# Pacing of the gather refills against the scatter-adds on the GpSimd queue of a GNN message-passing kernel

A Trainium2 kernel in raw Bass, reviewed for correctness before it was run.

## The reference

~~~python
import numpy as np
import jax
import jax.numpy as jnp
def _softmax(x, axis=-1):
    return jax.nn.softmax(x, axis=axis)
def _gelu(x):
    return jax.nn.gelu(x, approximate=True)
def _silu(x):
    return jax.nn.silu(x)
def _sigmoid(x):
    return jax.nn.sigmoid(x)
def _layernorm(x, axis=-1, eps=1e-05):
    m = jnp.mean(x, axis=axis, keepdims=True)
    v = jnp.var(x, axis=axis, keepdims=True)
    return (x - m) / jnp.sqrt(v + eps)
def _scatter_add(tgt, idx, src, axis=0):
    return tgt.at[idx].add(src)
def _segment_sum(src, seg, n):
    return jax.ops.segment_sum(src, seg, n)
kernel_name = 'mk_gnn_preln_d1_gnn_r64_dbebd1'
def setup_inputs(seed: int=0):
    np.random.seed(seed)
    _w = jnp.asarray
    def _rec_inputs():
        import jax
        import jax.numpy as jnp
        _gk = jax.random.key(seed)
        x = -8.776e-05 + 1 * jax.random.normal(jax.random.fold_in(_gk, 1), (50000, 512), jnp.float32)
        src = jax.random.randint(jax.random.fold_in(_gk, 2), (12500,), 0, 50000, jnp.int32)
        dst = jnp.minimum((50000 * jax.random.uniform(jax.random.fold_in(_gk, 3), (12500,)) ** 2.0).astype(jnp.int32), 49999)
        _o = jnp.argsort(dst, stable=True)
        src = src[_o]
        dst = dst[_o]
        return (x, src, dst)
    x, src, dst = _rec_inputs()
    def _L0_gnn_setup():
        import jax, jax.numpy as jnp
        import numpy as np
        N_NODES = 10000
        N_EDGES = 2500
        D_FEAT = 512
        OUT_CH = 512
        key = jax.random.key(seed)
        k1, k2, k3, k4 = jax.random.split(key, 4)
        x = jax.random.normal(k1, (N_NODES, D_FEAT), dtype=jnp.float32)
        edge_index = jax.random.randint(k2, (N_EDGES, 2), 0, N_NODES, dtype=jnp.int64)
        W = jax.random.normal(k3, (OUT_CH, 2 * D_FEAT), dtype=jnp.float32) / np.sqrt(2 * D_FEAT)
        b = jax.random.normal(k4, (OUT_CH,), dtype=jnp.float32) * 0.01
        return {'x': x, 'edge_index': edge_index, 'num_local_nodes': N_NODES, 'W': W, 'b': b}
    _L0_gnn_all = _L0_gnn_setup()
    _L0_gnn_in = {k: v for k, v in _L0_gnn_all.items() if k in ('W', 'b')}
    del _L0_gnn_all
    return {'x': x, 'src': src, 'dst': dst, 'L0_gnn_W': _L0_gnn_in['W'], 'L0_gnn_b': _L0_gnn_in['b']}
def reference(x, src, dst, L0_gnn_W, L0_gnn_b):
    import jax
    import jax.numpy as jnp
    def _L0_gnn_ref(x, edge_index, num_local_nodes, W, b):
        import jax, jax.numpy as jnp
        import numpy as np
        N_NODES = 10000
        N_EDGES = 2500
        D_FEAT = 512
        OUT_CH = 512
        src = edge_index[:, 0]
        tgt = edge_index[:, 1]
        x_i = x[src]
        x_j = x[tgt]
        x_ij = jnp.concatenate([x_i, x_j], axis=1)
        m_ij = jax.nn.relu(x_ij @ W.T + b)
        out = jax.ops.segment_sum(m_ij, src, num_segments=num_local_nodes)
        return out
    edge_index_t = jnp.stack([src, dst], axis=1)
    h = jnp.maximum(_layernorm(x, axis=-1), 0.0)
    x = x + _L0_gnn_ref(h, edge_index_t, 50000, L0_gnn_W, L0_gnn_b)
    return x
_drawn_inputs = setup_inputs
def setup_inputs(seed=0):
    import zlib
    import numpy as np
    out = dict(_drawn_inputs(seed))
    spreads = {}
    factors = {'L0_gnn_b': 8.0}
    for name, (base, spread) in spreads.items():
        noise = np.random.default_rng([zlib.crc32(name.encode()), seed]).standard_normal(out[name].shape)
        drawn = base * np.exp(spread * noise) if base else spread * noise
        out[name] = jnp.asarray(drawn.astype(out[name].dtype))
    for name, factor in factors.items():
        out[name] = (out[name] * factor).astype(out[name].dtype)
    return out
~~~

## The kernel before

This version passed the check below.

~~~python
import concourse.bass as bass
from concourse import mybir
from contextlib import ExitStack
def gnn_message_passing_kernel(
    nc: bass.Bass,
    x: bass.AP,
    node_cols: bass.AP,
    src_rows: bass.AP,
    w_chunks: bass.AP,
    bias: bass.AP,
    out: bass.AP,
):
    F32 = mybir.dt.float32
    F32R = mybir.dt.float32r
    I32 = mybir.dt.int32
    ALU = mybir.AluOpType
    ACT = mybir.ActivationFunctionType
    P = 128
    N, D = x.shape
    TILES = node_cols.shape[1] // 2
    OUT = bias.shape[1]
    SIDES = 2
    KD = D // P
    K = SIDES * KD
    EPS = 1e-5
    TRIPLES = 12
    FIRST3 = TILES - 2 - 3 * TRIPLES
    GROUPS = ([(f, 2) for f in range(0, FIRST3, 2)] + [(f, 3) for f in range(FIRST3, TILES - 2, 3)]
              + [(TILES - 2, 2)])
    W_LOADS = 4
    W_FIRST = 2
    XS = 8
    RAMP = 4
    RING = 52
    FIRST_ADD = 56
    ROWS = 4
    LANES = 32
    COPY_RUNS = 16
    COPY_ROWS = COPY_RUNS * 25
    COPIES = N // COPY_ROWS
    COPY_SLOTS = 5
    COPY_AHEAD = 3
    SMALL_ROUNDS = 2
    SMALL_PIECE = 5 * D * 4
    assert N % COPY_ROWS == 0 and COPIES % COPY_SLOTS == 0 and TILES % 8 == 2 and RING % 8 == 4 and OUT == D and D == 512
    assert FIRST_ADD <= RING + 4 <= TILES - 12 and FIRST3 >= RING + 4 and FIRST3 % 2 == 0 and TRIPLES % 2 == 0
    ctx = ExitStack()
    with ctx:
        def sb(name, shape, dt):
            return ctx.enter_context(nc.sbuf_tensor(name, shape, dt))
        def ps(name, shape):
            return ctx.enter_context(nc.psum_tensor(name, shape, F32))
        def sem(name):
            return ctx.enter_context(nc.semaphore(name))
        w_hi = sb("w_hi", [P, K, OUT], F32R)
        w_lo = sb("w_lo", [P, K, OUT], F32R)
        bias_bc = sb("bias_bc", [P, OUT], F32)
        node_i = sb("node_i", [P, 2 * TILES], I32)
        src_f = sb("src_f", [P, TILES], F32)
        spare_i = sb("spare_i", [P, 3], I32)
        spare_f = sb("spare_f", [P, 3], F32)
        to_spare = sb("to_spare", [P, TILES], F32)
        identity = sb("identity", [P, P], F32)
        earlier = sb("earlier", [P, 3 * P], F32)
        eps = sb("eps", [P, 1], F32)
        warm = sb("warm", [P, 1], F32)
        add_i = sb("add_i", [P, TILES], I32)
        xg = sb("xg", [P, XS, SIDES, D], F32)
        stats = sb("stats", [P, 2, SIDES, 6], F32)
        mean_var = sb("mean_var", [P, 2, SIDES, 2], F32)
        std = sb("std", [P, 2, SIDES], F32)
        rough = sb("rough", [P, 2, SIDES], F32)
        newton = sb("newton", [P, 2, 3, SIDES], F32)
        rstd = sb("rstd", [P, 2, SIDES], F32)
        neg_mean = sb("neg_mean", [P, 2, SIDES], F32)
        ht_hi = sb("ht_hi", [P, 2, SIDES, KD * P], F32R)
        ht_lo = sb("ht_lo", [P, 2, SIDES, KD * P], F32R)
        row_lanes = sb("row_lanes", [P, ROWS, 2 * P], I32)
        src_row = sb("src_row", [P, 3 * P], I32)
        same = sb("same", [P, 6, P], F32R)
        found = sb("found", [P, 3 * P], F32)
        count = sb("count", [P, 2], F32)
        move = sb("move", [P, 2], F32)
        zb = sb("zb", [P, OUT], F32)
        m_hi = sb("m_hi", [P, 3, OUT], F32R)
        m_lo = sb("m_lo", [P, 3, OUT], F32R)
        ring = sb("ring", [P, RING, OUT], F32)
        ht_ps = [[ps(f"ht_ps{b}{s}", [P, KD * P]) for s in range(SIDES)] for b in range(2)]
        z_ps = [ps(f"z_ps{b}", [P, OUT]) for b in range(2)]
        agg_ps = [ps(f"agg_ps{b}", [P, OUT]) for b in range(2)]
        nodes_loaded = sem("nodes_loaded")
        w_loaded = [sem(f"w_loaded{n}") for n in range(W_LOADS)]
        bias_loaded = sem("bias_loaded")
        copied = [sem(f"copied{j}") for j in range(COPY_SLOTS)]
        consts = sem("consts")
        eps_made = sem("eps_made")
        spare_made = sem("spare_made")
        x_arrived = [sem(f"x_arrived{b}") for b in range(XS)]
        first_arrived = [sem(f"first_arrived{s}") for s in range(SIDES)]
        first_mean = sem("first_mean")
        first_std = sem("first_std")
        first_rstd = sem("first_rstd")
        lanes_made = sem("lanes_made")
        row_arrived = [sem(f"row_arrived{b}") for b in range(ROWS)]
        row_spread = sem("row_spread")
        scattered = sem("scattered")
        src_cast = sem("src_cast")
        w_hi_ready = sem("w_hi_ready")
        w_lo_ready = sem("w_lo_ready")
        stats_done = sem("stats_done")
        var_ready = sem("var_ready")
        std_ready = sem("std_ready")
        rstd_done = sem("rstd_done")
        mean_ready = sem("mean_ready")
        centred = sem("centred")
        h_ready = sem("h_ready")
        transposed = sem("transposed")
        hi_ready = sem("hi_ready")
        lo_ready = sem("lo_ready")
        mm_done = sem("mm_done")
        biased = sem("biased")
        mhi_ready = sem("mhi_ready")
        mlo_ready = sem("mlo_ready")
        same_ready = sem("same_ready")
        counted = sem("counted")
        moved = sem("moved")
        add_ready = sem("add_ready")
        agg_done = sem("agg_done")
        ring_filled = sem("ring_filled")
        last_filled = sem("last_filled")
        def place(t, b):
            if not isinstance(t, int) or t < FIRST3:
                return b, t - b, 2
            if t >= TILES - 2:
                return 1 - b, t - b, 2
            pos = (t - FIRST3) % 3
            return pos, t - pos, 3
        def sums_before(t, b):
            pos, first, size = place(t, b)
            if isinstance(t, int) and first == 0:
                return 0
            last = place(first - 1, 1)[2] if isinstance(t, int) else 2
            return first - last + min(pos + 1, last)
        block = ctx.enter_context(nc.Block(no_gpsimd_drain=True))
        @block.sync
        def _(sp):
            sp.dma_start(node_i[:, :], node_cols).then_inc(nodes_loaded, 16)
            w_of = w_chunks.rearrange("p (k o) -> p k o", o=OUT)
            for n in range(W_LOADS):
                if n == 2:
                    for side in range(SIDES):
                        sp.wait_ge(first_arrived[side], 16)
                ks = slice(n * K // W_LOADS, (n + 1) * K // W_LOADS)
                sp.dma_start(ring[:, ks, :], w_of[:, ks, :]).then_inc(w_loaded[n], 16)
            sp.dma_start(bias_bc[:, :], bias.to_broadcast([P, OUT])).then_inc(bias_loaded, 16)
            out_runs = out[0:N, :].rearrange("(c a b) d -> c a (b d)", a=COPY_RUNS, c=COPIES)
            x_runs = x.rearrange("(c a b) d -> c a (b d)", a=COPY_RUNS, c=COPIES)
            rounds = COPIES // COPY_SLOTS
            def copy(n, j, piece=None):
                if j >= COPY_AHEAD:
                    sp.wait_ge(copied[j - COPY_AHEAD], 16 * (n + 1))
                elif not (isinstance(n, int) and n == 0):
                    sp.wait_ge(copied[j - COPY_AHEAD + COPY_SLOTS], 16 * n)
                sp.dma_start(out_runs[COPY_SLOTS * n + j], x_runs[COPY_SLOTS * n + j], max_dma_last_dim=piece
                             ).then_inc(copied[j], 16)
            for n in range(SMALL_ROUNDS):
                for j in range(COPY_SLOTS):
                    copy(n, j, SMALL_PIECE)
            with sp.Fori(SMALL_ROUNDS, rounds) as n:
                for j in range(COPY_SLOTS):
                    copy(n, j)
            sp.wait_ge(scattered, 16 * TILES)
        @block.gpsimd
        def _(pool):
            def gather_side(t, s):
                b = t % XS
                if s == 0 and t >= RAMP:
                    pool.wait_ge(transposed, SIDES * (max(t - XS, (t - RAMP + 1) // 2) + 1))
                if t == 0 and s == 0:
                    pool.wait_ge(nodes_loaded, 16)
                column = s * TILES + t
                nc.gpsimd.indirect_dma_start(
                    out=xg[:, b, s, :], out_offset=None, in_=x,
                    in_offset=bass.IndirectOffsetOnAxis(ap=node_i[:, column:column + 1], axis=0),
                    bounds_check=last_node, oob_is_err=False
                ).then_inc(first_arrived[s] if t == 0 else x_arrived[b], 16)
            def add(group):
                first, size = GROUPS[group]
                if group == 0:
                    for j in range(COPY_SLOTS):
                        pool.wait_ge(copied[j], 16 * (COPIES // COPY_SLOTS))
                else:
                    pool.wait_ge(scattered, 16 * first)
                if group < len(GROUPS) - 1:
                    pool.wait_ge(add_ready, first + size)
                for t in range(first, first + size):
                    if group == len(GROUPS) - 1:
                        pool.wait_ge(add_ready, t + 1)
                    if t == TILES - 1:
                        pool.wait_ge(last_filled, 1)
                    else:
                        pool.wait_ge(ring_filled, t + 1)
                    nc.gpsimd.indirect_dma_start(
                        out=out, out_offset=bass.IndirectOffsetOnAxis(ap=add_i[:, t:t + 1], axis=0),
                        in_=ring[:, t % RING, :], in_offset=None, bounds_check=last_row,
                        compute_op=ALU.add).then_inc(scattered, 16)
            nc.gpsimd.memset(row_lanes[:, :, :], 0).then_inc(lanes_made, 1)
            last_node = pool.to_reg(N - 1)
            last_row = pool.to_reg(N + 3 * P - 1)
            nc.gpsimd.iota(spare_i[:, :], pattern=[[P, 3]], base=N, channel_multiplier=1).then_inc(spare_made, 1)
            nc.gpsimd.memset(eps[:, :], EPS).then_inc(eps_made, 1)
            pool.wait_ge(consts, 2)
            nc.gpsimd.affine_select(out=identity[:, :], in_=identity[:, :], compare_op=ALU.not_equal, fill=1.0,
                                    base=0, pattern=[[-1, P]], channel_multiplier=1).then_inc(consts, 1)
            nc.gpsimd.affine_select(out=earlier[:, 2 * P:], in_=earlier[:, 2 * P:], compare_op=ALU.is_gt,
                                    fill=0.0, base=0, pattern=[[-1, P]], channel_multiplier=1
                                    ).then_inc(consts, 1)
            for t in range(FIRST_ADD):
                for s in range(SIDES):
                    gather_side(t, s)
            gathered = SIDES * FIRST_ADD
            for group, (first, size) in enumerate(GROUPS):
                add(group)
                if size == 3:
                    wanted = gathered + 3
                else:
                    wanted = SIDES * FIRST_ADD + 2 + min(group, 2) + group * 17 // 8
                while gathered < min(wanted, SIDES * TILES):
                    gather_side(gathered // SIDES, gathered % SIDES)
                    gathered += 1
        @block.vector
        def _(dve):
            def statistics(t, m):
                b = m % 2
                dve.wait_ge(x_arrived[m], 4 * (t - m) + (0 if m == 0 else 32))
                for s in range(SIDES):
                    nc.vector.bn_stats(stats[:, b, s, :], xg[:, m, s, :]).then_inc(stats_done, 1)
            def aggregate(t, b):
                if isinstance(t, int):
                    dve.wait_ge(stats_done, SIDES * (t + 1))
                for s in range(SIDES):
                    nc.vector.bn_aggr(mean_var[:, b, s, :], stats[:, b, s, :]).then_inc(var_ready, 1)
                dve.wait_ge(var_ready, SIDES * (t + 1))
                nc.vector.tensor_scalar(neg_mean[:, b, :], mean_var[:, b, :, 0], -1.0, None, ALU.mult
                                        ).then_inc(mean_ready, 1)
            def scales(t, b):
                dve.wait_ge(std_ready, t + 1)
                nc.vector.reciprocal(rough[:, b, :], std[:, b, :]).then_inc(rstd_done, 1)
                dve.wait_ge(rstd_done, 5 * t + 1)
                nc.vector.scalar_tensor_tensor(out=newton[:, b, 0, :], in0=mean_var[:, b, :, 1], scalar=EPS,
                                               in1=rough[:, b, :], op0=ALU.add, op1=ALU.mult
                                               ).then_inc(rstd_done, 1)
                dve.wait_ge(rstd_done, 5 * t + 2)
                nc.vector.tensor_tensor(newton[:, b, 1, :], newton[:, b, 0, :], rough[:, b, :], ALU.mult
                                        ).then_inc(rstd_done, 1)
                dve.wait_ge(rstd_done, 5 * t + 3)
                nc.vector.tensor_scalar(newton[:, b, 2, :], newton[:, b, 1, :], -0.5, 1.5, ALU.mult, ALU.add
                                        ).then_inc(rstd_done, 1)
                dve.wait_ge(rstd_done, 5 * t + 4)
                nc.vector.tensor_tensor(rstd[:, b, :], newton[:, b, 2, :], rough[:, b, :], ALU.mult
                                        ).then_inc(rstd_done, 1)
            def low_parts(t, b):
                for s in range(SIDES):
                    dve.wait_ge(hi_ready, SIDES * t + s + 1)
                    nc.vector.tensor_tensor(ht_lo[:, b, s, :], ht_ps[b][s][:, :], ht_hi[:, b, s, :].bitcast(F32),
                                            ALU.subtract).then_inc(lo_ready, 1)
            def add_bias(t, b):
                dve.wait_ge(mm_done, t + 1)
                if not isinstance(t, int):
                    dve.wait_ge(stats_done, SIDES * (t + 4))
                nc.vector.tensor_tensor(zb[:, :], z_ps[b][:, :], bias_bc[:, :], ALU.add).then_inc(biased, 1)
            def same_source(t, m):
                b = m % 2
                pos, first, size = place(t, b)
                if size == 3:
                    if b == 0 or pos == 0:
                        dve.wait_ge(row_arrived[m // 2], 2 * (t - m) + 16)
                    nc.vector.stream_shuffle(src_row[:, pos * P:(pos + 1) * P], row_lanes[:, m // 2, b * P:(b + 1) * P],
                                             [0] * LANES).then_inc(row_spread, 1)
                    dve.wait_ge(row_spread, t + 1)
                elif isinstance(t, int) and t == TILES - 2:
                    dve.wait_ge(row_arrived[m // 2], 2 * (t - m) + 16)
                    for half in range(2):
                        nc.vector.stream_shuffle(src_row[:, half * P:(half + 1) * P],
                                                 row_lanes[:, m // 2, (1 - half) * P:(2 - half) * P], [0] * LANES
                                                 ).then_inc(row_spread, 1)
                    dve.wait_ge(row_spread, t + 2)
                elif b == 0:
                    dve.wait_ge(row_arrived[m // 2], 2 * (t - m) + 16)
                    nc.vector.stream_shuffle(src_row[:, 0:2 * P], row_lanes[:, m // 2, :], [0] * LANES
                                             ).then_inc(row_spread, 2)
                    dve.wait_ge(row_spread, t + 2)
                if not (isinstance(t, int) and t < 2):
                    dve.wait_ge(agg_done, sums_before(t, b))
                width = (pos + 1) * P
                block = pos * (pos + 1) // 2
                row = src_row[:, 0:width]
                mine = src_f[:, bass.ds(t, 1)]
                nc.vector.tensor_scalar(same[:, block:block + pos + 1, :].rearrange("p a j -> p (a j)"), row, mine,
                                        None, ALU.is_equal).then_inc(same_ready, 1)
                nc.vector.scalar_tensor_tensor(out=found[:, 0:width], in0=row, scalar=mine,
                                               in1=earlier[:, 3 * P - width:], op0=ALU.is_equal, op1=ALU.mult,
                                               accum_out=count[:, b:b + 1]).then_inc(counted, 1)
            def lanes(t, b):
                dve.wait_ge(counted, t + 1)
                nc.vector.scalar_tensor_tensor(out=move[:, b:b + 1], in0=count[:, b:b + 1], scalar=0.5,
                                               in1=to_spare[:, bass.ds(t, 1)], op0=ALU.is_gt, op1=ALU.mult
                                               ).then_inc(moved, 1)
                dve.wait_ge(moved, t + 1)
                nc.vector.tensor_tensor(add_i[:, bass.ds(t, 1)], move[:, b:b + 1], src_f[:, bass.ds(t, 1)],
                                        ALU.add).then_inc(add_ready, 1)
            def message_low(t, b):
                pos = place(t, b)[0]
                dve.wait_ge(mhi_ready, t + 1)
                nc.vector.scalar_tensor_tensor(out=m_lo[:, pos, :], in0=zb[:, :], scalar=0.0,
                                               in1=m_hi[:, pos, :].bitcast(F32), op0=ALU.max, op1=ALU.subtract
                                               ).then_inc(mlo_ready, 1)
            def step(s, m):
                b = m % 2
                def has(d):
                    return not isinstance(s, int) or 0 <= s + d < TILES
                if has(2):
                    statistics(s + 2, (m + 2) % XS)
                if has(-1):
                    add_bias(s - 1, 1 - b)
                if has(2):
                    aggregate(s + 2, b)
                if has(-1):
                    same_source(s - 1, (m - 1) % XS)
                if isinstance(s, int) and s == 0:
                    low_parts(1, 1)
                if has(2):
                    scales(s + 2, b)
                if has(1) and not (isinstance(s, int) and s == 0):
                    low_parts(s + 1, 1 - b)
                if has(-1):
                    message_low(s - 1, 1 - b)
                    lanes(s - 1, 1 - b)
            nc.vector.memset(identity[:, :], 0.0).then_inc(consts, 1)
            nc.vector.memset(earlier[:, :], 1.0).then_inc(consts, 1)
            dve.wait_ge(nodes_loaded, 16)
            dve.wait_ge(spare_made, 1)
            nc.vector.tensor_copy(src_f[:, :], node_i[:, 0:TILES]).then_inc(src_cast, 1)
            nc.vector.tensor_copy(spare_f[:, :], spare_i[:, :]).then_inc(src_cast, 1)
            dve.wait_ge(src_cast, 2)
            for b in range(2):
                nc.vector.scalar_tensor_tensor(out=to_spare[:, b:FIRST3:2], in0=src_f[:, b:FIRST3:2], scalar=-1.0,
                                               in1=spare_f[:, b:b + 1].to_broadcast([P, FIRST3 // 2]),
                                               op0=ALU.mult, op1=ALU.add).then_inc(src_cast, 1)
            for b in range(3):
                nc.vector.scalar_tensor_tensor(out=to_spare[:, FIRST3 + b:TILES - 2:3],
                                               in0=src_f[:, FIRST3 + b:TILES - 2:3], scalar=-1.0,
                                               in1=spare_f[:, b:b + 1].to_broadcast([P, TRIPLES]),
                                               op0=ALU.mult, op1=ALU.add).then_inc(src_cast, 1)
            nc.vector.scalar_tensor_tensor(out=to_spare[:, TILES - 2:], in0=src_f[:, TILES - 2:], scalar=-1.0,
                                           in1=spare_f[:, 0:2], op0=ALU.mult, op1=ALU.add).then_inc(src_cast, 1)
            def w_low_parts(first, end):
                for k in range(first, end):
                    dve.wait_ge(w_hi_ready, k + 1)
                    nc.vector.tensor_tensor(w_lo[:, k, :], ring[:, k, :], w_hi[:, k, :].bitcast(F32),
                                            ALU.subtract).then_inc(w_lo_ready, 1)
            def first_moments(s, mean_sem):
                dve.wait_ge(first_arrived[s], 16)
                nc.vector.bn_stats(stats[:, 0, s, :], xg[:, 0, s, :]).then_inc(stats_done, 1)
                dve.wait_ge(stats_done, s + 1)
                nc.vector.bn_aggr(mean_var[:, 0, s, :], stats[:, 0, s, :]).then_inc(var_ready, 1)
                dve.wait_ge(var_ready, s + 1)
                nc.vector.tensor_scalar(neg_mean[:, 0, s:s + 1], mean_var[:, 0, s, 0:1], -1.0, None, ALU.mult
                                        ).then_inc(mean_sem, 1)
            def first_scale(s, std_sem, rstd_sem):
                near = rough[:, 0, s:s + 1]
                dve.wait_ge(std_sem, 1)
                nc.vector.reciprocal(near, std[:, 0, s:s + 1]).then_inc(rstd_sem, 1)
                dve.wait_ge(rstd_sem, 1)
                nc.vector.scalar_tensor_tensor(out=newton[:, 0, 0, s:s + 1], in0=mean_var[:, 0, s, 1:2], scalar=EPS,
                                               in1=near, op0=ALU.add, op1=ALU.mult).then_inc(rstd_sem, 1)
                dve.wait_ge(rstd_sem, 2)
                nc.vector.tensor_tensor(newton[:, 0, 1, s:s + 1], newton[:, 0, 0, s:s + 1], near, ALU.mult
                                        ).then_inc(rstd_sem, 1)
                dve.wait_ge(rstd_sem, 3)
                nc.vector.tensor_scalar(newton[:, 0, 2, s:s + 1], newton[:, 0, 1, s:s + 1], -0.5, 1.5, ALU.mult,
                                        ALU.add).then_inc(rstd_sem, 1)
                dve.wait_ge(rstd_sem, 4)
                nc.vector.tensor_tensor(rstd[:, 0, s:s + 1], newton[:, 0, 2, s:s + 1], near, ALU.mult
                                        ).then_inc(rstd_sem, 1)
            def first_low_part(s):
                dve.wait_ge(hi_ready, s + 1)
                nc.vector.tensor_tensor(ht_lo[:, 0, s, :], ht_ps[0][s][:, :], ht_hi[:, 0, s, :].bitcast(F32),
                                        ALU.subtract).then_inc(lo_ready, 1)
            w_low_parts(0, W_FIRST)
            first_moments(0, first_mean)
            first_scale(0, first_std, first_rstd)
            first_moments(1, mean_ready)
            first_scale(1, std_ready, rstd_done)
            first_low_part(0)
            w_low_parts(W_FIRST, KD)
            first_low_part(1)
            statistics(1, 1)
            aggregate(1, 1)
            w_low_parts(KD, K)
            scales(1, 1)
            dve.wait_ge(bias_loaded, 16)
            dve.wait_ge(consts, 4)
            dve.wait_ge(src_cast, 8)
            for s in range(0, 3):
                step(s, s)
            rounds = (FIRST3 - 2) // XS
            with dve.Fori(3, 3 + XS * (rounds - 1) + 1, XS) as s:
                for d in range(XS):
                    step(s + d, (3 + d) % XS)
            for s in range(3 + XS * rounds, TILES + 1):
                step(s, s % XS)
            dve.wait_ge(agg_done, TILES)
            nc.vector.tensor_copy(ring[:, (TILES - 1) % RING, :], agg_ps[0][:, :]).then_inc(last_filled, 1)
        @block.scalar
        def _(act):
            def load_row(t, slot):
                act.dma_start(row_lanes[0::LANES, slot, :],
                              src_rows[0:1, bass.ds(t * P, 2 * P)].to_broadcast([P // LANES, 2 * P])
                              ).then_inc(row_arrived[slot], 16)
            def w_high_parts(first, end):
                for k in range(first, end):
                    if k % (K // W_LOADS) == 0:
                        act.wait_ge(w_loaded[k // (K // W_LOADS)], 16)
                    nc.scalar.copy(w_hi[:, k, :], ring[:, k, :]).then_inc(w_hi_ready, 1)
            def high_parts(t, b):
                for s in range(SIDES):
                    act.wait_ge(transposed, SIDES * t + s + 1)
                    if s == 0 and not (isinstance(t, int) and t < 2):
                        act.wait_ge(mm_done, t - 1)
                    nc.scalar.copy(ht_hi[:, b, s, :], ht_ps[b][s][:, :]).then_inc(hi_ready, 1)
            def centre(t, m):
                b = m % 2
                act.wait_ge(mean_ready, t + 1)
                for s in range(SIDES):
                    nc.scalar.activation(xg[:, m, s, :], xg[:, m, s, :], ACT.Relu, bias=neg_mean[:, b, s:s + 1]
                                         ).then_inc(centred, 1)
            def divide(t, m):
                b = m % 2
                act.wait_ge(rstd_done, 5 * (t + 1))
                for s in range(SIDES):
                    act.wait_ge(centred, SIDES * t + s + 1)
                    nc.scalar.activation(xg[:, m, s, :], xg[:, m, s, :], ACT.Copy, scale=rstd[:, b, s:s + 1]
                                         ).then_inc(h_ready, 1)
            def deviation(t, b):
                act.wait_ge(var_ready, SIDES * (t + 1))
                nc.scalar.activation(std[:, b, :], mean_var[:, b, :, 1], ACT.Sqrt, bias=eps[:, :]
                                     ).then_inc(std_ready, 1)
            def message_high(t, b):
                act.wait_ge(biased, t + 1)
                if not (isinstance(t, int) and t < 2):
                    act.wait_ge(agg_done, sums_before(t, b))
                nc.scalar.activation(m_hi[:, place(t, b)[0], :], zb[:, :], ACT.Relu).then_inc(mhi_ready, 1)
            def store_sum(t, bank, again):
                act.wait_ge(agg_done, t + 1)
                slot = t - RING if again else t
                nc.scalar.copy(ring[:, bass.ds(slot, 1), :].rearrange("p a o -> p (a o)"), agg_ps[bank][:, :]
                               ).then_inc(ring_filled, 1)
            def store_pair(t, again):
                if again:
                    act.wait_ge(scattered, 16 * (t - RING) + 32)
                for b in range(2):
                    store_sum(t + b, b, again)
            def step(s, m, again=False):
                b = m % 2
                def has(d):
                    return not isinstance(s, int) or 0 <= s + d < TILES
                triple = isinstance(s, int) and FIRST3 <= s - 4 < TILES - 2 and (s - 4 - FIRST3) % 3 == 0
                if triple:
                    act.wait_ge(scattered, 16 * (s - 1 - RING))
                    store_sum(s - 4, 0, True)
                    store_sum(s - 3, 1, True)
                    if s == TILES - 1:
                        store_sum(s - 2, 0, True)
                if has(1):
                    high_parts(s + 1, 1 - b)
                if has(-1):
                    message_high(s - 1, 1 - b)
                if has(2):
                    deviation(s + 2, b)
                    centre(s + 2, (m + 2) % XS)
                if triple and s < TILES - 1:
                    store_sum(s - 2, 0, True)
                if b and has(-3) and place(s - 3, 0)[2] == 2:
                    store_pair(s - 3, again)
                if b and has(-3) and has(2 * ROWS - 2):
                    act.wait_ge(counted, s - 1)
                    load_row(s + 2 * ROWS - 3, (m - 3) % XS // 2)
                if has(2):
                    divide(s + 2, (m + 2) % XS)
            act.wait_ge(lanes_made, 1)
            for pair in range(ROWS):
                load_row(2 * pair, pair)
            act.wait_ge(eps_made, 1)
            nc.scalar.activation(warm[:, :], eps[:, :], ACT.Sqrt)
            w_high_parts(0, W_FIRST)
            def first_centre(s, mean_sem, std_sem):
                act.wait_ge(var_ready, s + 1)
                nc.scalar.activation(std[:, 0, s:s + 1], mean_var[:, 0, s, 1:2], ACT.Sqrt, bias=eps[:, :]
                                     ).then_inc(std_sem, 1)
                act.wait_ge(mean_sem, 1)
                nc.scalar.activation(xg[:, 0, s, :], xg[:, 0, s, :], ACT.Relu, bias=neg_mean[:, 0, s:s + 1]
                                     ).then_inc(centred, 1)
            def first_divide(s, rstd_sem):
                act.wait_ge(rstd_sem, 5)
                act.wait_ge(centred, s + 1)
                nc.scalar.activation(xg[:, 0, s, :], xg[:, 0, s, :], ACT.Copy, scale=rstd[:, 0, s:s + 1]
                                     ).then_inc(h_ready, 1)
            def first_high_part(s):
                act.wait_ge(transposed, s + 1)
                nc.scalar.copy(ht_hi[:, 0, s, :], ht_ps[0][s][:, :]).then_inc(hi_ready, 1)
            first_centre(0, first_mean, first_std)
            first_divide(0, first_rstd)
            first_centre(1, mean_ready, std_ready)
            first_high_part(0)
            first_divide(1, rstd_done)
            w_high_parts(W_FIRST, KD)
            first_high_part(1)
            w_high_parts(KD, K)
            deviation(1, 1)
            centre(1, 1)
            divide(1, 1)
            for s in range(0, 3):
                step(s, s)
            with act.Fori(3, RING - XS, XS) as s:
                for d in range(XS):
                    step(s + d, (3 + d) % XS)
            for s in range(RING - 1, RING + 3):
                step(s, s % XS)
            rounds = (FIRST3 - RING - 2) // XS
            if rounds:
                with act.Fori(RING + 3, RING + 3 + XS * (rounds - 1) + 1, XS) as s:
                    for d in range(XS):
                        step(s + d, (RING + 3 + d) % XS, again=True)
            for s in range(RING + 3 + XS * rounds, TILES):
                step(s, s % XS, again=True)
            act.wait_ge(scattered, 16 * (TILES - RING))
            store_sum(TILES - 2, 1, True)
            step(TILES, TILES % XS, again=True)
        @block.tensor
        def _(pe):
            def transposes(t, m):
                b = m % 2
                for s in range(SIDES):
                    pe.wait_ge(h_ready, SIDES * t + s + 1)
                    if not (isinstance(t, int) and t < 2):
                        pe.wait_ge(lo_ready, SIDES * (t - 2) + s + 1)
                    for k in range(KD):
                        last = nc.tensor.transpose(ht_ps[b][s][:, k * P:(k + 1) * P],
                                                   xg[:, m, s, k * P:(k + 1) * P], identity[:, :])
                    last.then_inc(transposed, 1)
            def products(t, b, sides=(0, 1)):
                if not (isinstance(t, int) and t < 2):
                    pe.wait_ge(biased, t - 1)
                for s in sides:
                    pe.wait_ge(lo_ready, SIDES * t + s + 1)
                    for k in range(KD):
                        if isinstance(t, int) and t == 0:
                            pe.wait_ge(w_lo_ready, s * KD + k + 1)
                        hi = ht_hi[:, b, s, k * P:(k + 1) * P]
                        lo = ht_lo[:, b, s, k * P:(k + 1) * P]
                        c = s * KD + k
                        nc.tensor.matmul(z_ps[b][:, :], hi, w_hi[:, c, :], start=(c == 0), stop=False)
                        nc.tensor.matmul(z_ps[b][:, :], hi, w_lo[:, c, :], start=False, stop=False)
                        last = nc.tensor.matmul(z_ps[b][:, :], lo, w_hi[:, c, :], start=False, stop=(c == K - 1))
                if sides[-1] == 1:
                    last.then_inc(mm_done, 1)
            def sum_of(bank, terms):
                for n, (blk, pos) in enumerate(terms):
                    nc.tensor.matmul(agg_ps[bank][:, :], same[:, blk, :], m_hi[:, pos, :], start=(n == 0), stop=False)
                    last = nc.tensor.matmul(agg_ps[bank][:, :], same[:, blk, :], m_lo[:, pos, :], start=False,
                                            stop=(n == len(terms) - 1))
                last.then_inc(agg_done, 1)
            def sums_of_pair(t):
                pe.wait_ge(same_ready, t + 2)
                if not isinstance(t, int) or t >= 2:
                    pe.wait_ge(ring_filled, t)
                pe.wait_ge(mlo_ready, t + 2)
                sum_of(0, ((0, 0), (1, 1)))
                sum_of(1, ((2, 1),))
            def first_sums_of_triple(t):
                pe.wait_ge(same_ready, t + 3)
                pe.wait_ge(ring_filled, t)
                pe.wait_ge(mlo_ready, t + 3)
                sum_of(0, ((0, 0), (1, 1), (3, 2)))
                sum_of(1, ((2, 1), (4, 2)))
            def last_sum_of_triple(t):
                pe.wait_ge(ring_filled, t + 1)
                sum_of(0, ((5, 2),))
            def first_of_last_pair(t):
                pe.wait_ge(same_ready, t + 1)
                pe.wait_ge(ring_filled, t)
                pe.wait_ge(mlo_ready, t + 1)
                sum_of(1, ((2, 1),))
                nc.tensor.matmul(agg_ps[0][:, :], same[:, 1, :], m_hi[:, 1, :], start=True, stop=False)
                nc.tensor.matmul(agg_ps[0][:, :], same[:, 1, :], m_lo[:, 1, :], start=False, stop=False)
            def second_of_last_pair(t):
                pe.wait_ge(same_ready, t + 1)
                pe.wait_ge(mhi_ready, t + 1)
                nc.tensor.matmul(agg_ps[0][:, :], same[:, 0, :], m_hi[:, 0, :], start=False, stop=False)
                pe.wait_ge(mlo_ready, t + 1)
                nc.tensor.matmul(agg_ps[0][:, :], same[:, 0, :], m_lo[:, 0, :], start=False, stop=True
                                 ).then_inc(agg_done, 1)
            def step(s, m, pair=None, triple=None, rest=None):
                b = m % 2
                def has(d):
                    return not isinstance(s, int) or 0 <= s + d < TILES
                if has(1):
                    transposes(s + 1, (m + 1) % XS)
                if rest:
                    last_sum_of_triple(s - 4)
                if has(0):
                    products(s, b)
                if pair:
                    sums_of_pair(s - 2)
                if triple:
                    first_sums_of_triple(s - 3)
            pe.wait_ge(consts, 4)
            transposes(0, 0)
            products(0, 0)
            transposes(1, 1)
            products(1, 1, (0,))
            transposes(2, 2)
            products(1, 1, (1,))
            step(2, 2, pair=True)
            rounds = (FIRST3 - 2) // XS
            with pe.Fori(3, 3 + XS * (rounds - 1) + 1, XS) as s:
                for d in range(XS):
                    step(s + d, (3 + d) % XS, pair=d % 2 == 1)
            for s in range(3 + XS * rounds, TILES - 1):
                in_triples = FIRST3 < s
                step(s, s % XS, pair=s % 2 == 0 and s <= FIRST3,
                     triple=in_triples and s > FIRST3 + 2 and (s - FIRST3) % 3 == 0,
                     rest=in_triples and s > FIRST3 + 3 and (s - FIRST3) % 3 == 1)
            last_sum_of_triple(TILES - 5)
            products(TILES - 1, 1, (0,))
            first_of_last_pair(TILES - 2)
            products(TILES - 1, 1, (1,))
            second_of_last_pair(TILES - 1)
def kernel(x, src, dst, L0_gnn_W, L0_gnn_b):
    import numpy as np
    import concourse.bacc as bacc
    from concourse import mybir as mb
    from concourse.bass_utils import run_bass_kernel_spmd
    x, src, dst, w, b = (np.asarray(a) for a in (x, src, dst, L0_gnn_W, L0_gnn_b))
    n, d = x.shape
    edges = src.shape[0]
    tiles = -(-edges // 128)
    pad = tiles * 128 - edges
    src_pad = np.concatenate([src, np.full(pad, n, src.dtype)]).reshape(tiles, 128)
    dst_pad = np.concatenate([dst, np.full(pad, 0, dst.dtype)]).reshape(tiles, 128)
    arrays = {
        "x": np.ascontiguousarray(x),
        "node_cols": np.ascontiguousarray(np.concatenate([src_pad.T, dst_pad.T], axis=1)),
        "src_rows": np.ascontiguousarray(src_pad.reshape(1, -1)),
        "w_chunks": np.ascontiguousarray(w.T.reshape(-1, 128, w.shape[0]).transpose(1, 0, 2).reshape(128, -1)),
        "bias": np.ascontiguousarray(b.reshape(1, -1)),
    }
    nc = bacc.Bacc("TRN2", target_bir_lowering=False, num_devices=1, dynamic_dma_scratch_size=8192)
    args = [nc.dram_tensor(name, a.shape, mb.dt.from_np(a.dtype), kind="ExternalInput").ap()
            for name, a in arrays.items()]
    out = nc.dram_tensor("out", (n + 384, d), mb.dt.float32, kind="ExternalOutput").ap()
    gnn_message_passing_kernel(nc, *args, out)
    result = run_bass_kernel_spmd(nc, [arrays], core_ids=[0])
    return result.results[0]["out"][:n]
~~~

## The change

The GpSimd queue issues the indirect gathers of node rows and the indirect accumulating scatters of edge sums. After the two scatters of a pair group, the change holds back the next gathers until one scatter's worth of completions has been counted on `scattered`. The gathers then compete less with the scatters for the DMA engines, and the next group's `pool.wait_ge(scattered, 16 * first)` is met sooner. Triple groups, and groups after the last gather, keep their old order.

~~~diff
--- before.py
+++ after.py
@@ -224,8 +224,10 @@
                 if size == 3:
                     wanted = gathered + 3
                 else:
                     wanted = SIDES * FIRST_ADD + 2 + min(group, 2) + group * 17 // 8
+                if gathered < SIDES * TILES and size == 2:
+                    pool.wait_ge(scattered, 16 * (first + 1))
                 while gathered < min(wanted, SIDES * TILES):
                     gather_side(gathered // SIDES, gathered % SIDES)
                     gathered += 1
         @block.vector
~~~

## The check

The check is the build for the chip, then a run in the instruction-level simulator with its race detector on. The run must end, and the outputs must be finite and agree with the reference within bounds. The ways it can end:

A. it passes
B. a data race: two accesses to the same memory (SBUF, PSUM or DRAM) that nothing orders, a PSUM bank conflict among them
C. a semaphore race: a wait that different increments can meet, or an increment or clear that is not ordered with a wait and can change what the wait sees
D. deadlock or hang: instructions wait on each other for ever, whether the build finds the cycle, the simulator stops, or the run times out
E. NaN or inf turns up in an output or on the way
F. wrong values: finite, but they differ from the reference by more than the check allows
G. a read of memory that was never written or still holds another tile's data, or an access out of bounds
H. the build refuses the kernel: no space, an operand or instruction that the hardware rules do not allow, or a check of the builder such as low-precision accumulation
I. the chip stops the program with an error

## The review, before the run

With 12500 edges, `TILES` is 98 and `FIRST3` is 60. `GROUPS` is therefore 30 pairs (tiles 0 to 59), 12 triples (60 to 95) and a last pair. 196 gathers exist and 112 are issued before group 0. The refill targets are 114, 119, 122 and so on, reaching 177 after group 29. The triples fetch the rest by group 36. The new wait thus runs in groups 0 to 29 and never in the last pair.

**Deadlock.** When `pool.wait_ge(scattered, 16 * (first + 1))` is reached, both scatters of the group have been issued and their `ring_filled` and `add_ready` waits have passed. Nothing they need is still to be issued by Pool. The total reaches `16 * (first + 2)`, so the wait ends. Safe.

**Data.** The refilled `xg` slots are guarded by `transposed` inside `gather_side`, unchanged. Gathers read `x` and scatters write `out`, so no refill depends on a scatter's data. `ring` reuse is still ordered by ACT's waits on `scattered`. Scatter groups are still serialised by `pool.wait_ge(scattered, 16 * first)`. The extra wait only removes overlap. Shapes, dtypes, numerics, PSUM banks and space are untouched.

**Semaphore `scattered`.** This is the doubtful place. Each scatter ends in `.then_inc(scattered, 16)`, and both members of a pair use this one semaphore. In group 0, tiles 0 and 1 are issued with no completion wait between them, then Pool waits for 16. Tile 0 alone gives 16, and so does tile 1 alone. Engine by engine, a mixture such as 9 increments from tile 0 and 7 from tile 1 also gives 16. In group 1 the base is 32, tiles 2 and 3 are in flight, and the wait is for 48. The same ambiguity returns in all 30 groups. The Trainium skill's page "DMA: Bandwidth & Descriptors" says that a DMA's engines finish independently, that two transfers sharing a semaphore can fill each other's count, and that one queue gives no completion order. The threshold therefore does not identify a completed scatter.

The older Pool and pair waits avoid this. `16 * first` falls on a group boundary, where every issued scatter must have finished and no later one has been issued. `store_pair` waits for `16 * (t - RING) + 32`, also a pair boundary. The final `16 * (TILES - RING)` is 16*46, another boundary.

The triple code's `act.wait_ge(scattered, 16 * (s - 1 - RING))` needs closer reading. At `s = 64` it asks for 16*11, inside the pair (10, 11). ACT has by then passed `deviation(65, ...)`. Tile 65's second side is gather index 131, which Pool issues in group 8, after its wait for 16*16. Tiles 10 and 11 are therefore already ordered before that ACT wait. At `s = 70` the value is 16*17, while tile 71's gather follows Pool's wait for 16*28. The later odd values are covered the same way. These old waits do not show that a fresh wait inside a pair is accepted.

The new wait has no such cover: it immediately follows the two issues, and no earlier wait observes either completion. The rest of the kernel uses separate semaphores where one of several DMAs in flight must be recognised: `first_arrived[s]`, `w_loaded[n]`, `copied[j]`, `row_arrived[b]`. That suggests the race detector does not accept queue order as completion order.

The way out would be a detector that treats DMAs of one Pool queue as completing in order. No data depends on which scatter finished, so the values would then be right and the run would pass.

The least trustworthy line is `pool.wait_ge(scattered, 16 * (first + 1))`, first reached in group 0 with two scatters outstanding.

Chances: A 0.17, B 0.02, C 0.76, D 0.02, E 0.00, F 0.01, G 0.01, H 0.01, I 0.00.

Forecast: C

## The result

The version failed with a semaphore race.

~~~text
SemaphoreRace: Pool (I-321) waits for semaphore $133 scattered >= 16, which can be met by Pool (I-317) (incremented it to 16) and also by Pool (I-319) (incremented it to 32): on hardware the wait may pass after either.
~~~

## The repair

A later version passed the same check. Against the failing version:

~~~diff
--- before.py
+++ after.py
@@ -145,6 +145,9 @@
         @block.sync
         def _(sp):
             sp.dma_start(node_i[:, :], node_cols).then_inc(nodes_loaded, 16)
+            out_runs = out[0:N, :].rearrange("(c a b) d -> c a (b d)", a=COPY_RUNS, c=COPIES)
+            x_runs = x.rearrange("(c a b) d -> c a (b d)", a=COPY_RUNS, c=COPIES)
+            sp.dma_start(out_runs[0], x_runs[0], max_dma_last_dim=SMALL_PIECE).then_inc(copied[0], 16)
             w_of = w_chunks.rearrange("p (k o) -> p k o", o=OUT)
             for n in range(W_LOADS):
                 if n == 2:
@@ -153,8 +156,6 @@
                 ks = slice(n * K // W_LOADS, (n + 1) * K // W_LOADS)
                 sp.dma_start(ring[:, ks, :], w_of[:, ks, :]).then_inc(w_loaded[n], 16)
             sp.dma_start(bias_bc[:, :], bias.to_broadcast([P, OUT])).then_inc(bias_loaded, 16)
-            out_runs = out[0:N, :].rearrange("(c a b) d -> c a (b d)", a=COPY_RUNS, c=COPIES)
-            x_runs = x.rearrange("(c a b) d -> c a (b d)", a=COPY_RUNS, c=COPIES)
             rounds = COPIES // COPY_SLOTS
             def copy(n, j, piece=None):
                 if j >= COPY_AHEAD:
@@ -164,7 +165,7 @@
                 sp.dma_start(out_runs[COPY_SLOTS * n + j], x_runs[COPY_SLOTS * n + j], max_dma_last_dim=piece
                              ).then_inc(copied[j], 16)
             for n in range(SMALL_ROUNDS):
-                for j in range(COPY_SLOTS):
+                for j in range(0 if n else 1, COPY_SLOTS):
                     copy(n, j, SMALL_PIECE)
             with sp.Fori(SMALL_ROUNDS, rounds) as n:
                 for j in range(COPY_SLOTS):
@@ -225,8 +226,6 @@
                     wanted = gathered + 3
                 else:
                     wanted = SIDES * FIRST_ADD + 2 + min(group, 2) + group * 17 // 8
-                if gathered < SIDES * TILES and size == 2:
-                    pool.wait_ge(scattered, 16 * (first + 1))
                 while gathered < min(wanted, SIDES * TILES):
                     gather_side(gathered // SIDES, gathered % SIDES)
                     gathered += 1
~~~

## Which parts matter

Each of these was run through the same check:

- only the part of the repair at lines 148 to 148 (from `w_of = w_chunks.rearrange("p (k o) -> p k o", o=OUT)`) of the failing version: failed with a data race ("RaceCondition: Single-core race (core 0) / WRITE(out) without proper synchronization with prior op WRITE(out) that updates copied0 to 16, but this WRITE only waited on copied0 >= 0. Both are SDMA packets (numbered per (queue, engine) ring, over the whole run, in the order their producers registered them): prior is packets on HWDGE queue of SP (qSPDynamicHW) engines 0,1,2,3,4,5,6,7,8,9,10,11,12,13,14,15 (#1 on engine 0); current is packets on HWDGE queue of SP (qSPDynamicHW) engines 0,1,2,3,4,5,6,7,8,9,10,11,12,13,14,15 (#7 on engine 0): same ring (engine")
- only the part of the repair at lines 167 to 167 (from `for j in range(COPY_SLOTS):`) of the failing version: deadlocked ("DeadlockException: Deadlock detected! / simulate(): machine quiescent with 7 timeline(s) still parked — deadlock: /   core 0 I-1142: parked on SemWait { wait: SyncWait { sync_type: semaphore, id: 114, ant_name: Some("x_arrived0"), wait_mode: sem_ge_reg, wait_value: None, wait_reg: Some("DVE_tmp_1139") }, receive_overhead_ns: 7 }")
- only the part of the repair at lines 228 to 229 (from `if gathered < SIDES * TILES and size == 2:`) of the failing version: passed the check

## Why

**The fault.** The cause is the inserted line `pool.wait_ge(scattered, 16 * (first + 1))`. It stands right after `add(group)`. For a pair, `add` issues two indirect scatters, each ending in `.then_inc(scattered, 16)`, and no wait on `scattered` separates them.

Group 0 has `first` = 0 and `size` = 2. `scattered` starts at 0, and the scatters of tiles 0 and 1 raise it by 16 each. Of the 196 gathers, 112 have been issued, so the condition `gathered < SIDES * TILES and size == 2` holds and Pool waits for `16 * (0 + 1)` = 16.

The message fits these numbers. In issue order, I-317 brings the count to 16 and I-319 to 32, and I-321 waits for 16. Both transfers are outstanding, so if the second finishes first, it alone satisfies the wait. A count of 16 therefore does not say which scatter has completed. In judging this wait, the tool lets the increments of two DMAs of one Pool queue land in either order.

By the same arithmetic, every pair group up to group 29 has this shape: a base of `16 * first`, two scatters in flight and a threshold in the middle. The message shows only the first.

The older wait `pool.wait_ge(scattered, 16 * first)` is different. At that point exactly `first` scatters have been issued, so the value is reached only when all of them have finished.

**What removes it.** Deleting the two lines at 228 to 229 passed the check alone. It removes the ambiguous wait itself and restores the Pool order of the earlier passing version. This is a cure: no memory access relied on the wait. Reuse of `xg` is guarded by `transposed`, scatter groups are serialised by `16 * first`, and ACT has its own waits before it reuses `ring`.

**What has nothing to do with it.** The other lines issue the first `x`-to-`out` copy ahead of the weight loads and skip it in the later loop. They only work together.

- The early copy alone, the part at line 148, writes `out_runs[0]` twice. In round 0, slot 0, `copy` has no wait, so the second write is unordered with the first. The tool says it "only waited on copied0 >= 0".
- The skip alone, line 167, never issues that copy. SP issues slots 1 and 2, then at slot 3 waits for `copied[0]` to reach 16, which nothing will raise. Pool's `add(0)`, earlier in its code than any refill, waits for every `copied[j]` to reach 16 * 25. The refills behind it, beginning with tile 56 into slot 0 of `xg`, are never issued. That agrees with the parked wait on `x_arrived0`.

Both of those runs kept the Pool wait and stopped on another error, so they say nothing for or against it.

**Not settled.** No run shows the pacing kept in a legal form. Waiting for `16 * (first + 2)` before the refills would sit on a group boundary, and separate semaphores for the two members of a pair would name one scatter; neither was run. Whether the pacing would have gained time is not shown either.

## On a chip

By the Trainium skill's page "DMA: Bandwidth & Descriptors", two in-flight DMAs on one semaphore can fill each other's count, so on a chip the wait could pass after either scatter, or after a mixture of their engine increments. The code lets no data depend on it, so the expected harm is only that the gathers start at an undefined moment, not wrong values; no chip run is shown.

## The review in hindsight

The forecast was right. The deciding step was putting numbers to group 0: "Tile 0 alone gives 16, and so does tile 1 alone", with no completion wait between the two issues. The tool reported exactly that pair of increments. The review also kept the harmless data side apart from the semaphore question and named the one way it could pass, a detector that trusts queue order. The message rules that out for this Pool queue.

Closing the older mid-pair waits such as `16 * (s - 1 - RING)` mattered, because they look like a precedent. The review showed that an earlier Pool wait already orders the scatters involved.

One real slip did not affect the verdict. The refill targets are given as "114, 119, 122", but `SIDES * FIRST_ADD + 2 + min(group, 2) + group * 17 // 8` gives 114, 117 and 120 for groups 0 to 2. The later figures that the argument uses (177 after group 29, and groups 8 and 36) are correct.

## What to carry to other kernels

When a wait is added for pacing, list every DMA in flight on its semaphore at that point and ask whether a different set of them could reach the threshold. For DMAs in flight, a threshold below the total issued so far is ambiguous unless something, such as an earlier wait, already orders the members in doubt; queue order is not completion order. A race check can reject such a wait even when no data depends on it. Candidates to check instead are the full count issued so far, where every later transfer on that semaphore is issued only after a wait for that count (a wait on another engine needs that shown separately, as Pool's `16 * first` does here for ACT's pair waits), or a semaphore for each transfer that has to be recognised.
